# A change to a kernel

A Trainium2 kernel in raw Bass. Each change is traced through the code before it is run; then its result is given, and at the end why.

## The inputs

From the reference program:

~~~python
kernel_name = 'mk_xattn_ffn_d2_seqx_r8_87b434'
~~~

The reference program's inputs, by name, type and shape:

~~~text
x: float32 [32, 64, 512]
ctx_4096: float32 [32, 64, 512]
L0_xattn_Wq: float32 [512, 4096]
L0_xattn_bq: float32 [4096]
L0_xattn_Wkv: float32 [512, 2048]
L0_xattn_bkv: float32 [2048]
L0_xattn_Wo: float32 [4096, 512]
L0_xattn_bo: float32 [512]
L0_ffn_gate_w: float32 [512, 8]
L0_ffn_up_w: float32 [512, 1024]
L0_ffn_down_w: float32 [1024, 512]
L0_ffn_fc1_w: float32 [512, 256]
L0_ffn_fc2_w: float32 [256, 512]
L0_ffn_expert_w: float32 [256, 256]
L0_ffn_ln_gamma: float32 [512]
L0_ffn_ln_beta: float32 [512]
L1_xattn_wq: float32 [512, 512]
L1_xattn_wk: float32 [128, 512]
L1_xattn_wv: float32 [128, 512]
L1_xattn_wo: float32 [512, 512]
L1_xattn_ln_w: float32 [512]
L1_ffn_W_gate: float32 [512, 8]
L1_ffn_b_gate: float32 [8]
L1_ffn_W_e: float32 [8, 512, 512]
L1_ffn_b_e: float32 [8, 512]
~~~

## The kernel

This version passes the check below. Parts that the changes do not touch are left out, as marked.

~~~python
from contextlib import ExitStack
import concourse.bass as bass
from concourse import mybir
F32 = mybir.dt.float32
F16 = mybir.dt.float16
U32 = mybir.dt.uint32
ACT = mybir.ActivationFunctionType
ALU = mybir.AluOpType
AX = mybir.AxisListType
ds = bass.ds
P = 128
D = 512
KC = D // P
NTOK = 32 * 64
NT = NTOK // P
NC = 4
CH = NTOK // NC
TC = CH // P
BC = CH // 64
NG = 8
HG = 4
HD1 = 16
INT = 1024
LAT = 256
NE = 8
EPS = 1e-5
WS = 64.0
UN = 1.0 / WS
UN2 = UN * UN
PS = 64.0
SC0 = UN2 * P ** -0.5
# ... lines 32 to 44 stand in the diff
        def sem(name):
            return stack.enter_context(nc.semaphore(name))
        banks = [stack.enter_context(nc.psum_tensor(f"bank{i}", [P, 512], F32))[:, :] for i in range(8)]
        banks16 = [b.bitcast(F16) for b in banks]
        X = sb("X", NT * D, F32).rearrange("p (t d) -> p t d", t=NT)
        CT = sb("CT", NC * 2 * KC * CH).rearrange("p (c s k n) -> p c s k n", c=NC, s=2, k=KC)
        R1 = sb("R1", 16384)
        R2 = sb("R2", 21504)
        R3 = sb("R3", 4096, F32)
        AW = sb("AW", 10240)
        R4 = sb("R4", 13312)
        R5 = sb("R5", 1024, F32)
        yn = sb("yn", D, F32)
        ident = sb("ident", P)
        biases = sb("biases", 48, F32)
        lnwT = sb("lnwT", KC, F32)
        g0w = sb("g0w", 2 * KC * NE)
        g1w = sb("g1w", 2 * KC * NE)
# ... lines 63 to 74 left out
        def parts(region, off, k, n):
            return region[:, off:off + 2 * k * n].rearrange("p (s k n) -> p s k n", s=2, k=k)
        raw = R3.rearrange("p (s n) -> p s n", s=2)
        beb = R3.rearrange("p (e n) -> p e n", e=NE)
        xs = R4[:, 0:2048].rearrange("p (i s d) -> p i s d", i=2, s=2)
        XT = R1.rearrange("p (c s k n) -> p c s k n", c=NC, s=2, k=KC)
        GW = 10240
        WBq = [parts(R2, GW * i, KC, CH) for i in range(2)]
        WBkv = [parts(R2, GW * i + 4096, KC, 256) for i in range(2)]
        WBo = [parts(R2, GW * i + 6144, HG, D) for i in range(2)]
        qT = R4[:, 2048:6144].rearrange("p (s b h l) -> p s b h l", s=2, b=BC, h=HG)
        raw_q0 = R2[:, GW:GW + 4096].bitcast(F32)
        raw_kv0 = R2[:, GW + 4096:GW + 6144].bitcast(F32)
        raw_o0 = R2[:, GW + 6144:GW + 10240].bitcast(F32)
        kT = R4[:, 6144:7168].rearrange("p (s n) -> p s n", s=2)
        V = R4[:, 7168:9216].rearrange("p (b s d) -> p b s d", b=BC, s=2)
        oT = R4[:, 9216:13312].rearrange("p (s h n) -> p s h n", s=2, h=HG)
        Eb = AW[:, 0:2048].bitcast(F32).rearrange("p (k m) -> p k m", m=64)
# ... lines 93 to 98 stand in the diff
        T1 = parts(R4, 2048, KC, CH)
        xlT, eoT = parts(R4, 6144, 2, CH), parts(R4, 8192, 2, CH)
        rel = R4[:, 10240:12288].bitcast(F32).rearrange("p (i n) -> p i n", i=2)
        h32 = R4[:, 12288:13312].bitcast(F32)
        hT = parts(R1, 8192, INT // P, CH)
        gamb, betb = R5[:, 0:D], R5[:, D:2 * D]
        bob = R5[:, 0:D]
        We = [parts(R1 if e < 4 else R2, 4096 * (e % 4), KC, D) for e in range(NE)]
        Wq1, Wkv1, Wo1 = parts(AW, 0, KC, D), parts(AW, 4096, KC, 256), parts(AW, 6144, 4, D)
        T2 = [parts(R4, 2048, KC, P), parts(R4, 3072, KC, P)]
        qs = R4[:, 4096:6144].rearrange("p (h s d) -> p h s d", h=32, s=4)
        PT1 = R4[:, 4096:6144]
        ks = R4[:, 6144:7168].rearrange("p (g j s d) -> p g j s d", g=NG, j=2, s=4)
        qT1 = R4[:, 7168:9216].rearrange("p (b t l) -> p b t l", b=2, t=16)
        kT1 = R4[:, 9216:10240].rearrange("p (g n) -> p g n", g=NG)
        V1 = R4[:, 10240:10752].rearrange("p (b s n) -> p b s n", b=2, s=2)
# ... lines 115 to 121 left out
        raw_in = [sem("raw_in0"), sem("raw_in1")]
        x_in = [sem(f"x_in{c}") for c in range(NC)]
        const_in, gb_in, be_in, out_done = sem("const_in"), sem("gb_in"), sem("be_in"), sem("out_done")
        w_scaled, w_hi, w_lo = sem("w_scaled"), sem("w_hi"), sem("w_lo")
        w0_hi, w0_lo = sem("w0_hi"), sem("w0_lo")
        kv0_in, q0_in, o0_in, ctx0_in, bias_in = (sem(n) for n in ("kv0_in", "q0_in", "o0_in", "ctx0_in", "bias_in"))
        ctx_hi, ctx_lo = sem("ctx_hi"), sem("ctx_lo")
        id_zero, id_ready, bias_ready, bo_added = sem("id_zero"), sem("id_ready"), sem("bias_ready"), sem("bo_added")
        n_bn, n_mv, n_arg, n_ln, n_r0, n_a, n_a2, n_b, n_r = (sem("n_" + s) for s in "bn mv arg ln r0 a a2 b r".split())
        n_xn, n_hi, n_lo, n_turned, n_stored = (sem("n_" + s) for s in "xn hi lo turned stored".split())
        p_mm, p_hi, p_lo = sem("p_mm"), sem("p_hi"), sem("p_lo")
        s_mm, s_max, s_sub, s_exp, s_sum, s_rec, s_prob, s_phi, s_plo = (
            sem("s_" + s) for s in "mm max sub exp sum rec prob phi plo".split())
        t_mm, t_ev = sem("t_mm"), sem("t_ev")
        o_mm, o_hi, o_lo = sem("o_mm"), sem("o_hi"), sem("o_lo")
        y_mm, y_add = sem("y_mm"), sem("y_add")
        u_mm, u_rel, u_sq, u_hi, u_lo = (sem("u_" + s) for s in "mm rel sq hi lo".split())
        g_mm, g_top, g_sum = sem("g_mm"), sem("g_top"), sem("g_sum")
        f_mm, f_rt, f_y, f_t, f_g, f_b, f_add = (sem("f_" + s) for s in "mm rt y t g b add".split())
        y_bn, y_mv, y_arg, y_ln, y_r0, y_a, y_a2, y_b, y_r = (sem("y_" + s) for s in "bn mv arg ln r0 a a2 b r".split())
        a_q, a_qhi, a_qlo, a_kv, a_kvhi, a_klo, a_kdup = (sem("a_" + s) for s in "q qhi qlo kv kvhi klo kdup".split())
        a_tq, a_tqev, a_tk, a_tkev = (sem("a_" + s) for s in "tq tqev tk tkev".split())
        b_s, b_max, b_sub, b_exp, b_sum, b_rec, b_phi, b_plo = (
            sem("b_" + s) for s in "s max sub exp sum rec phi plo".split())
        b_t, b_tev, b_o, b_on, b_ohi, b_olo = (sem("b_" + s) for s in "t tev o on ohi olo".split())
        a_to, a_toev, a_y, a_add = (sem("a_" + s) for s in "to toev y add".split())
# ... lines 148 to 160 stand in the diff
                sp.dma_start(X[:, c * TC:(c + 1) * TC, :],
                             x[c * CH:(c + 1) * CH, :].rearrange("(t p) d -> p t d", p=P)).then_inc(x_in[c], 16)
            def piece(k, src, conv_before):
                w(sp, w_lo, conv_before)
                n = src.shape[1]
                sp.dma_start(raw[:, kp(k), 0:n], src).then_inc(raw_in[kp(k)], 16)
            def kp(k):
                return k[1] if isinstance(k, tuple) else k % 2
            cuts = ((0, 2048), (2048, 3072), (3072, 5120))
            sp.dma_start(raw_kv0, wB[0, :, 2048:3072]).then_inc(kv0_in, 16)
            sp.dma_start(raw[:, 1, :], ctxT[0]).then_inc(ctx0_in, 16)
            x_chunk(0)
            sp.dma_start(raw_q0, wB[0, :, 0:2048]).then_inc(q0_in, 16)
            sp.dma_start(biases, biasB).then_inc(bias_in, 16)
            x_chunk(1)
            piece(4, ctxT[1], 0)
            sp.dma_start(raw_o0, wB[0, :, 3072:5120]).then_inc(o0_in, 16)
            sp.dma_start(bob, bo.broadcast_to([P, D])).then_inc(const_in, 16)
            sp.dma_start(lnwT, lnw).then_inc(const_in, 16)
            sp.dma_start(bgb, bg.broadcast_to([P, NE])).then_inc(const_in, 16)
            for c in range(2, NC):
                x_chunk(c)
            sp.wait_ge(ctx_lo, 1)
            piece(5, ctxT[2], 0)
# ... lines 185 to 212 stand in the diff
            sp.wait_ge(out_done, 16 * NT)
        @block.gpsimd
        def _(pool):
            g = nc.gpsimd
            g.memset(ident, 0.0).then_inc(id_zero, 1)
            pool.wait_ge(id_zero, 1)
            g.affine_select(out=ident, in_=ident, compare_op=ALU.not_equal, fill=1.0, base=0,
                            pattern=[[-1, P]], channel_multiplier=1).then_inc(id_ready, 1)
            g.iota(iota8, pattern=[[1, NE]], base=0, channel_multiplier=0,
                   allow_small_or_imprecise_dtypes=True).then_inc(id_ready, 1)
            def split(conv, src, hi, lo, scale=WS, row_scale=None):
                if row_scale is None:
                    g.tensor_scalar(src, src, scale, 1.0, ALU.mult, ALU.mult).then_inc(w_scaled, 1)
                else:
                    for k in range(KC):
                        last = g.tensor_scalar(src[:, k * D:(k + 1) * D], src[:, k * D:(k + 1) * D],
                                               row_scale[:, k:k + 1], scale, ALU.mult, ALU.mult)
                    last.then_inc(w_scaled, 1)
                alone(pool, w_scaled, conv + 1)
                g.tensor_scalar(hi, src, 1.0, 1.0, ALU.mult, ALU.mult).then_inc(w_hi, 1)
                pool.wait_ge(w_hi, conv + 1)
                g.tensor_tensor(lo, src, hi, ALU.subtract).then_inc(w_lo, 1)
            def halves(region, off, total, start=0, n=None):
                n = total if n is None else n
                return region[:, off + start:off + start + n], region[:, off + total + start:off + total + start + n]
            FINE = 512
            def split_fine(conv, src, hi, lo, scale):
                n = src.shape[1]
                cuts = [slice(a, a + FINE) for a in range(0, n, FINE)]
                if scale is None:
                    pool.sem_inc(w_scaled, 1)
                else:
                    for q in cuts:
                        last = g.tensor_scalar(src[:, q], src[:, q], scale, 1.0, ALU.mult, ALU.mult)
                    last.then_inc(w_scaled, 1)
                    pool.wait_ge(w_scaled, conv + 1)
                for q in cuts:
                    last = g.tensor_scalar(hi[:, q], src[:, q], 1.0, 1.0, ALU.mult, ALU.mult)
                last.then_inc(w_hi, 1)
                pool.wait_ge(w_hi, conv + 1)
                for q in cuts:
                    last = g.tensor_tensor(lo[:, q], src[:, q], hi[:, q], ALU.subtract)
                last.then_inc(w_lo, 1)
            def landed(k):
                pool.wait_ge(raw_in[k % 2], 16 * (k // 2 - 1))
# ... lines 258 to 261 left out
            def group_piece(k, slot, arrivals, par, j):
                alone(pool, raw_in[slot], arrivals * 16)
                off, n = ((0, 2048), (4096, 1024), (6144, 2048))[j]
                hi, lo = halves(R2, GW * par + off, n)
                split(k, raw[:, slot, 0:n], hi, lo)
# ... lines 267 to 271 left out
            g.memset(V[64:P, :, 1, :], 0.0).then_inc(z_ready, 1)
            pool.wait_ge(z_ready, 1)
            pool.wait_ge(bias_in, 16)
            g.tensor_scalar(biases, biases, WS, 1.0, ALU.mult, ALU.mult).then_inc(bias_ready, 1)
# ... lines 276 to 278 left out
            for counted in (w_scaled, w_hi, w_lo):
                pool.sem_inc(counted, 3)
            pool.wait_ge(p_lo, 4)
            pool.wait_ge(o0_in, 16)
            split_fine(3, raw_o0, *halves(R2, 6144, 2048), WS)
            ctx_piece(4, 1)
            pool.wait_ge(const_in, 48)
            add_bo(0)
# ... lines 287 to 339 stand in the diff
                    if e > 1:
                        pool.wait_ge(e_acc, n * (NE - 1) + e - 1)
                    g.tensor_tensor(acc, acc, tmp[:, e % 2, :], ALU.add).then_inc(e_acc, 1)
                pool.wait_ge(e_acc, n * (NE - 1) + NE - 1)
                xt = X[:, ds(n, 1), :].rearrange("p a d -> p (a d)")
                g.tensor_tensor(xt, xt, acc, ALU.add).then_inc(x_done, 1)
            add_experts(0)
            with pool.Fori(1, NT) as n:
                add_experts(n)
        def newton(dve, s, k, n, sem_r0, sem_a, sem_a2, sem_b, sem_r):
            v_, r0, a_, b_, r_ = (s[:, m * k:(m + 1) * k] for m in (0, 2, 3, 4, 5))
            dve.wait_ge(sem_r0, n + 1)
            nc.vector.tensor_tensor(a_, v_, r0, ALU.mult).then_inc(sem_a, 1)
            dve.wait_ge(sem_a, n + 1)
            nc.vector.tensor_tensor(b_, a_, r0, ALU.mult).then_inc(sem_a2, 1)
            dve.wait_ge(sem_a2, n + 1)
            nc.vector.tensor_scalar(a_, b_, -0.5, 1.5, ALU.mult, ALU.add).then_inc(sem_b, 1)
            dve.wait_ge(sem_b, n + 1)
            nc.vector.tensor_tensor(r_, r0, a_, ALU.mult).then_inc(sem_r, 1)
# ... lines 359 to 381 left out
        def chunk_xn(dve, n, t, xt, buf):
            if t >= 2:
                dve.wait_ge(n_lo, n - 1)
            nc.vector.tensor_scalar(buf[:, t % 2, :], xt, cmv[:, t, 0:1], croot[:, 5 * TC + t:5 * TC + t + 1],
                                    ALU.subtract, ALU.mult).then_inc(n_xn, 1)
        def tile_lo(dve, n, par, src, turned=None):
            dve.wait_ge(n_hi, n + 1)
            w(dve, n_turned, n - 1 if turned is None else turned)
            nc.vector.tensor_tensor(xs[:, par, 1, :], src, xs[:, par, 0, :], ALU.subtract).then_inc(n_lo, 1)
        def tile_hi(act, n, par, src, turned=None):
            act.wait_ge(n_xn, n + 1)
            w(act, n_turned, n - 1 if turned is None else turned)
            nc.scalar.activation(xs[:, par, 0, :], src, ACT.Copy).then_inc(n_hi, 1)
        def tile_turn(pe, n, par, bank, stored):
            pe.wait_ge(n_lo, n + 1)
# ... lines 397 to 405 left out
        def norm_stats(dve, n, par, xt, rms=False):
# ... lines 407 to 411 left out
            nc.vector.tensor_scalar(s[:, 8:9], s[:, 7:8], 1.0 + EPS if rms else 1.0, EPS * EPS if rms else EPS,
                                    ALU.mult, ALU.add).then_inc(n_arg, 1)
        def norm_root(act, n, par):
            root(act, stat[:, 16 * par + 8:16 * par + 14], 1, n - 24, n_arg, n_ln, n_r0)
        def norm_apply(dve, n, par, xt, buf):
            s = stat[:, 16 * par:16 * par + 16]
            newton(dve, s[:, 8:14], 1, n - 24, n_r0, n_a, n_a2, n_b, n_r)
            nc.vector.tensor_scalar(buf, xt, s[:, 6:7], s[:, 13:14], ALU.subtract, ALU.mult).then_inc(n_xn, 1)
# ... lines 420 to 434 left out
        def _(pe):
# ... lines 436 to 448 left out
            def b_proj(s, c, par, j, place=None):
                n = s * 6 + (j if place is None else place)
                w(pe, p_lo, n - 1)
                if isinstance(s, int) and 0 < s < NC and j == 4:
                    pe.wait_ge(w_lo, s + 4)
                if j < 5:
                    W_ = WBq[par] if j < 4 else WBkv[par]
                    src = XT if j < 4 else CT
# ... lines 457 to 491 left out
            def b_out(s, par, t):
# ... lines 493 to 495 left out
                group3(banks[4 + t % 2], [(lambda p, h=h: oT[:, p, h, t * P:(t + 1) * P],
                                           lambda p, h=h: WBo[par][:, p, h, :]) for h in range(HG)], y_mm)
            def bank_read(c, q):
                kind, m = JOBS[q]
                if kind == UP:
                    pe.wait_ge(u_rel, c * 8 + m + 1)
                else:
                    pe.wait_ge(u_lo, c * 12 + q + 1)
            def ffn_job(c, q):
                kind, m = JOBS[q]
# ... lines 506 to 512 stand in the diff
                        mm = group3(banks[5][:, t * NE:(t + 1) * NE],
                                    [(lambda p, k=k: T1[:, p, k, t * P:(t + 1) * P],
                                      lambda p, k=k: Wg0[:, p, k, :]) for k in range(KC)], None)
                    mm.then_inc(g_mm, 1)
                    pe.wait_ge(u_lo, c * 12 + 4)
                group3(banks[q % 2], [(lambda p, k=k: wt[:, p, k, m * P:(m + 1) * P], lambda p, k=k: src[:, p, k, :])
                                      for k in range(n)], u_mm)
            def b_step(s, c, par, last, norm=None, split=None):
                def turn(t):
                    if norm is not None:
                        tile_turn(pe, norm + t, t % 2, 2 + t % 2, norm + t - 1)
                pe.wait_ge(p_lo, 6 if isinstance(s, int) and s == 0 else s * 6 + 5)
                b_scores(s, 0)
                b_scores(s, 1)
                if last:
                    for t in range(TC):
                        b_out(s - 1, par, t)
# ... lines 530 to 548 left out
                if split is not None:
                    pe.wait_ge(w_lo, split)
# ... lines 551 to 571 left out
            pe.wait_ge(z_ready, 1)
            for place, j in enumerate(FIRST):
# ... lines 574 to 580 left out
                b_proj(0, 0, 0, j, place)
                if place >= 4:
                    for t in (0, 1) if place == 4 else (2, 3):
                        tile_turn(pe, TC + t, t % 2, 2 + t % 2, TC + t - 1)
            pe.wait_ge(n_stored, 2 * TC)
            for s in range(NC):
# ... lines 587 to 593 stand in the diff
            def ffn_chunk(c, last):
                for q in range(12):
                    ffn_job(c, q)
                for t in range(TC):
                    if t >= 2:
                        pe.wait_ge(f_y, c * TC + t - 1)
# ... lines 600 to 606 stand in the diff
                                       for k in range(INT // P)], f_mm, (u_lo, c * 12 + 12) if t == 0 else None)
                    group3(banks[bf], [(lambda p, k=k: eoT[:, p, k, tt], lambda p, k=k: Wfc2[:, p, k, :])
                                       for k in range(2)], f_mm)
                    n = c * TC + NT + TC
                    if last and t == 0:
                        tile_turn(pe, 32, 0, 4, 32)
                    elif not last and t < 2:
                        for u in (2 * t, 2 * t + 1):
# ... lines 615 to 621 stand in the diff
            ffn_chunk(NC - 1, True)
            def project(n, ctx_t, tt):
                pe.wait_ge(n_stored, attn_turn(n) + 1)
                group3(banks[0], [(lambda p, k=k: tt[:, p, k, :], lambda p, k=k: Wq1[:, p, k, :]) for k in range(KC)], a_q)
                group3(banks[1][:, 0:256], [(lambda p, k=k: ctx_t(p, k), lambda p, k=k: Wkv1[:, p, k, :])
                                            for k in range(KC)], a_kv)
            def turn_q(n):
                pe.wait_ge(a_qlo, n + 1)
                for t in range(16):
                    bank, k = 4 + t // 8, t % 8
                    last = pe.transpose(banks16[bank][:, k * P:(k + 1) * P],
                                        qs[:, 2 * t:2 * t + 2].rearrange("p h s d -> p (h s d)"), ident)
                last.then_inc(a_tq, 1)
            def turn_k(n):
                pe.wait_ge(a_kdup, n + 1)
                for g in range(NG):
                    last = pe.transpose(banks16[6][:, g * P:(g + 1) * P], ks[:, g].rearrange("p j s d -> p (j s d)"), ident)
                last.then_inc(a_tk, 1)
            def scores(n, b):
# ... lines 641 to 648 left out
                for blk in range(16):
                    j, g = blk % 2, blk // 2
                    rows = slice(64 * j, 64 * j + 48)
# ... lines 652 to 663 left out
            def weigh_v(n, b):
# ... lines 665 to 667 left out
                for blk in range(16):
                    g = blk % NG
                    for p in range(2):
                        last = pe.matmul(banks[6][:, blk * 16:(blk + 1) * 16], PT1[:, blk * P:(blk + 1) * P],
                                         V1[:, b, p, g * 16:(g + 1) * 16], start=(p == 0), stop=(p == 1))
# ... lines 673 to 682 left out
                pe.wait_ge(a_toev, n + 1)
                group3(banks[0], [(lambda p, qu=qu: oT1[:, 2 * p + qu // 2, qu % 2, :], lambda p, qu=qu: Wo1[:, p, qu, :])
                                  for qu in range(4)], a_y)
            def gate(n, tt):
                pe.wait_ge(n_stored, ffn_turn(n) + 1)
                group3(banks[7][:, 0:NE], [(lambda p, k=k: tt[:, p, k, :], lambda p, k=k: Wg1[:, p, k, :])
# ... lines 689 to 695 stand in the diff
                                          for k in range(KC)], e_mm)
            def attn_step(n, buf, ctx_t):
                one, two, more = has(n, 1), has(n, 2), has(n, -1)
                scores(n, 0)
                if two:
                    expert(n - 2, 6, T2[buf])
                scores(n, 1)
                if two:
                    expert(n - 2, 7, T2[buf])
# ... lines 705 to 707 left out
                if one:
                    gate(n - 1, T2[1 - buf])
                    expert(n - 1, 0, T2[1 - buf])
# ... lines 711 to 726 left out
                if one:
                    expert(n - 1, 2 if more else 3, T2[1 - buf])
# ... lines 729 to 733 left out
                if one:
                    expert(n - 1, 3 if more else 4, T2[1 - buf])
                if more:
                    pe.wait_ge(b_on, n * 2 + 2)
                    turn_k(n + 1)
                output(n)
                if one and more:
                    expert(n - 1, 4, T2[1 - buf])
                if one:
# ... lines 743 to 756 stand in the diff
                    attn_step(i * 4 + k, k % 2, lambda p, kc, ch=ch, t=t: CT[:, ds(i + ch, 1), p, kc, t * P:(t + 1) * P]
                              .rearrange("p a n -> p (a n)"))
            for n in range(NT - 2, NT):
                attn_step(n, n % 2, ctx_tile(n + 1) if n < NT - 1 else None)
            n = NT - 1
            for e in (6, 7):
                expert(n - 1, e, T2[1 - n % 2])
            tile_turn(pe, ffn_stat(n), 0, 7, ffn_turn(n))
            gate(n, T2[n % 2])
            for e in range(NE):
                expert(n, e, T2[n % 2])
        @block.scalar
        def _(act):
# ... lines 770 to 773 left out
            def w0_part(dst, src):
                sc.activation(dst, src, ACT.Copy, scale=WS).then_inc(w0_hi, 1)
# ... lines 776 to 778 left out
            sc.activation(CT[:, 0, 0].rearrange("p k n -> p (k n)"), raw[:, 1, :], ACT.Copy).then_inc(ctx_hi, 1)
# ... lines 780 to 799 left out
            def b_step(s, g, gn, last, norm=None):
# ... lines 801 to 803 left out
                def hi(t):
# ... lines 805 to 905 left out
            act.wait_ge(y_mm, NG * NC * TC)
            def y_root(n):
                root(act, ystat[:, 8:14], 1, n, y_arg, y_ln, y_r0)
            def ffn_chunk(c, last):
                for q, (kind, m) in enumerate(JOBS):
                    act.wait_ge(u_mm, c * 12 + q + 1)
# ... lines 912 to 915 left out
                    else:
                        dst = (xlT if kind == FC1 else eoT)[:, 0, m, :]
                        sc.activation(dst, banks[q % 2], ACT.Copy, scale=UN).then_inc(u_hi, 1)
# ... lines 919 to 927 left out
                def store(t):
                    tile_store(act, n + t, 4 + t % 2, T1[:, :, :, t * P:(t + 1) * P].rearrange("p s k n -> p (s k) n"))
# ... lines 930 to 953 left out
            def expert(n, e):
                act.wait_ge(e_bias, n * NE + e + 1)
                if e == 0:
                    act.wait_ge(r_mask, n + 1)
                    w(act, x_done, n)
                dst = acc if e == 0 else tmp[:, e % 2, :]
                sc.activation(dst, tmp[:, e % 2, :], ACT.Relu, scale=msk[:, 16 + e:17 + e]).then_inc(e_rel, 1)
            def project_hi(n):
# ... lines 962 to 964 left out
                sc.activation(qs[:, :, 2, :], q, ACT.Copy).then_inc(a_qhi, 1)
# ... lines 966 to 1067 left out
        def _(dve):
# ... lines 1069 to 1073 left out
            def w0_rest(n, dst, src, hi):
                dve.wait_ge(w0_hi, n)
                v.scalar_tensor_tensor(out=dst, in0=src, scalar=WS, in1=hi, op0=ALU.mult, op1=ALU.subtract).then_inc(w0_lo, 1)
            w0_rest(1, WBkv[0][:, 1].rearrange("p k n -> p (k n)"), raw_kv0, WBkv[0][:, 0].rearrange("p k n -> p (k n)"))
            dve.wait_ge(ctx_hi, 1)
            v.tensor_tensor(CT[:, 0, 1].rearrange("p k n -> p (k n)"), raw[:, 1, :],
                            CT[:, 0, 0].rearrange("p k n -> p (k n)"), ALU.subtract).then_inc(ctx_lo, 1)
# ... lines 1081 to 1098 left out
            def lo(dst, src, bias, hi, done):
                v.scalar_tensor_tensor(out=dst, in0=src, scalar=bias, in1=hi, op0=ALU.add, op1=ALU.subtract).then_inc(done, 1)
            def proj_lo(s, g, j, place=None):
                dve.wait_ge(p_hi, s * 6 + (j if place is None else place) + 1)
# ... lines 1103 to 1113 left out
            def b_step(s, c, g, gn, last, norm=None):
# ... lines 1115 to 1135 left out
                def shift(hf):
# ... lines 1137 to 1141 left out
                    v.tensor_tensor(Eb[:, blocks(hf), :], S, wide(smx[:, blocks(hf)]), ALU.subtract).then_inc(s_sub, 1)
                def prob(hf):
# ... lines 1144 to 1150 left out
                    v.scalar_tensor_tensor(out=Eb[:, blocks(hf), :], in0=Eb[:, blocks(hf), :], scalar=PS,
                                           in1=wide(recs), op0=ALU.mult, op1=ALU.mult).then_inc(s_prob, 1)
                def plo(hf):
                    dve.wait_ge(s_phi, s * 2 + hf + 1)
                    v.tensor_tensor(PPb[:, blocks(hf), 1, :], Eb[:, blocks(hf), :], PPb[:, blocks(hf), 0, :],
                                    ALU.subtract).then_inc(s_plo, 1)
# ... lines 1157 to 1161 left out
                def add(s, c, t):
                    dve.wait_ge(y_mm, s * 4 + t + 1)
                    if isinstance(s, int) and s < NC:
                        dve.wait_ge(bo_added, s * TC + t + 1)
                    xt = x_tile(c * TC + t)
                    v.scalar_tensor_tensor(out=xt, in0=banks[4 + t % 2], scalar=UN2, in1=xt,
                                           op0=ALU.mult, op1=ALU.add).then_inc(y_add, 1)
                if last:
                    shift(0)
                    add(s - 1, c - 1, 0)
                    shift(1)
                    prob(0)
                    add(s - 1, c - 1, 1)
                    prob(1)
                    plo(0)
                    plo(1)
# ... lines 1178 to 1183 stand in the diff
                    xlo(1)
                    olo(0)
                    olo(1)
                    xnorm(2)
                    xnorm(3)
                    olo(2)
# ... lines 1190 to 1266 left out
            def y_norm(n):
                newton(dve, ystat[:, 8:14], 1, n, y_r0, y_a, y_a2, y_b, y_r)
                v.tensor_scalar(yn, yn, ystat[:, 6:7], ystat[:, 13:14], ALU.subtract, ALU.mult).then_inc(f_t, 1)
                dve.wait_ge(f_t, n + 1)
                v.tensor_tensor(yn, yn, gamb, ALU.mult).then_inc(f_g, 1)
# ... lines 1272 to 1276 left out
            def ffn_chunk(c, last):
                first = isinstance(c, int) and c == 0
                for q, (kind, m) in enumerate(JOBS):
# ... lines 1280 to 1300 left out
                    if kind == UP:
                        dve.wait_ge(u_rel, c * 8 + m + 1)
                        w(dve, u_lo, c * 12 + q)
                        v.tensor_tensor(h32, rel[:, m % 2, :], rel[:, m % 2, :], ALU.mult).then_inc(u_sq, 1)
                        dve.wait_ge(u_hi, c * 12 + q + 1)
                        v.tensor_tensor(hT[:, 1, m, :], h32, hT[:, 0, m, :], ALU.subtract).then_inc(u_lo, 1)
                    else:
                        dst = xlT if kind == FC1 else eoT
                        dve.wait_ge(u_hi, c * 12 + q + 1)
                        v.scalar_tensor_tensor(out=dst[:, 1, m, :], in0=banks[q % 2], scalar=UN,
                                               in1=dst[:, 0, m, :], op0=ALU.mult, op1=ALU.subtract).then_inc(u_lo, 1)
# ... lines 1312 to 1327 left out
                for t in range(TC):
                    n = c * TC + t
                    bd, bf = (6, 7) if t % 2 == 0 else (2, 3)
                    dve.wait_ge(f_mm, n * 2 + 2)
                    v.tensor_scalar(h32, banks[bf], rsum[:, t:t + 1], None, ALU.mult).then_inc(f_rt, 1)
                    dve.wait_ge(f_rt, n + 1)
                    v.scalar_tensor_tensor(out=yn, in0=banks[bd], scalar=UN, in1=h32, op0=ALU.mult, op1=ALU.add).then_inc(f_y, 1)
# ... lines 1335 to 1347 left out
            def mask_of(n):
                dve.wait_ge(r_mm, n + 1)
                v.scalar_tensor_tensor(out=lgt, in0=banks[7][:, 0:NE], scalar=UN, in1=bgb,
                                       op0=ALU.mult, op1=ALU.add).then_inc(r_lg, 1)
# ... lines 1352 to 1358 left out
                v.tensor_scalar(msk[:, 0:8], iota8, idxf[:, 0:1], 0.5, ALU.is_equal, ALU.mult).then_inc(r_m1, 1)
                v.tensor_scalar(msk[:, 8:16], iota8, idxf[:, 1:2], 0.5, ALU.is_equal, ALU.mult).then_inc(r_m2, 1)
# ... lines 1361 to 1364 left out
            def expert(n, e):
                dve.wait_ge(e_mm, n * NE + e + 1)
                if e == 2:
                    dve.wait_ge(e_rel, n * NE + 1)
                elif e > 2:
                    dve.wait_ge(e_acc, n * (NE - 1) + e - 2)
                else:
                    w(dve, e_acc, n * (NE - 1))
                v.scalar_tensor_tensor(out=tmp[:, e % 2, :], in0=banks[2 + e % 2], scalar=UN, in1=beb[:, e, :],
                                       op0=ALU.mult, op1=ALU.add).then_inc(e_bias, 1)
            def q_lo(n):
                dve.wait_ge(a_qhi, n + 1)
                v.tensor_tensor(qs[:, :, 1, :], banks[0].rearrange("p (h d) -> p h d", h=32), qs[:, :, 0, :],
                                ALU.subtract).then_inc(a_qlo, 1)
            def kv_lo(n):
# ... lines 1380 to 1388 left out
                v.tensor_copy(ks[:, :, 1, 0:3, :], ks[:, :, 0, 0:3, :]).then_inc(a_kdup, 1)
# ... lines 1390 to 1407 left out
            def probs_lo(n, b):
                dve.wait_ge(b_phi, n * 2 + b + 1)
                v.scalar_tensor_tensor(out=PP1[:, :, 1, :], in0=E1, scalar=PS, in1=PP1[:, :, 0, :],
                                       op0=ALU.mult, op1=ALU.subtract).then_inc(b_plo, 1)
            def out_scale(n, b):
                dve.wait_ge(b_o, n * 2 + b + 1)
                dve.wait_ge(b_rec, n * 2 + b + 1)
                v.tensor_tensor(on32.rearrange("p (k d) -> p k d", d=16), banks[6][:, 0:256].rearrange("p (k d) -> p k d", d=16),
                                wide(smx[:, 32:48], 16), ALU.mult).then_inc(b_on, 1)
            def out_lo(n, b):
                dve.wait_ge(b_ohi, n * 2 + b + 1)
                v.tensor_tensor(onh[:, b, 1, :], on32, onh[:, b, 0, :], ALU.subtract).then_inc(b_olo, 1)
            def attn_step(n):
# ... lines 1421 to 1471 left out
                v.scalar_tensor_tensor(out=xt, in0=banks[0], scalar=UN2, in1=xt, op0=ALU.mult, op1=ALU.add).then_inc(a_add, 1)
# ... lines 1473 to 1482 left out
            dve.wait_ge(be_in, 16)
# ... lines 1484 to 1492 left out
            for e in range(NE):
                expert(NT - 1, e)
def kernel(**inputs):
    import numpy as np
    import concourse.bacc as bacc
    from concourse.bass_utils import run_bass_kernel_spmd
    a = {k: np.asarray(v) for k, v in inputs.items()}
    def rows(m, k):
        return m.reshape(k, P, m.shape[1]).transpose(1, 0, 2).reshape(P, -1)
    ctx = a["ctx_4096"].reshape(NTOK, D)
    ctxT = np.stack([rows(ctx[c * CH:(c + 1) * CH].T, KC) for c in range(NC)])
    Wq, Wkv, Wo = a["L0_xattn_Wq"], a["L0_xattn_Wkv"], a["L0_xattn_Wo"]
    wB = np.stack([np.concatenate([
        rows(Wq[:, g * 512:(g + 1) * 512], KC),
        rows(np.concatenate([Wkv[:, g * P:(g + 1) * P], Wkv[:, 1024 + g * P:1024 + (g + 1) * P]], 1), KC),
        rows(Wo[g * 512:(g + 1) * 512], HG)], 1) for g in range(NG)])
# ... lines 1509 to 1532 stand in the diff
    return r.results[0]["out_0"].reshape(32, 64, D)
~~~

## The check

Each version is built for the chip and then run in the instruction-level simulator with its race detector on. The run must end, and the outputs must be finite and agree with the reference within bounds. A version can fail by a data race, a semaphore race, a deadlock, NaN or inf, wrong values, a read of memory that it has not written, or a refusal by the build. The simulator fills memory that was never written with NaN and refuses most reads of bytes that still belong to an earlier tile. The race detector takes semaphore waits and drains, with what follows from them, as order. Queue order serves between TensorE's matmuls and transposes, except in the row-tile case below; on another engine it does not order a compute instruction's write after an earlier compute instruction's read, whatever the distance. It also counts as data races, when nothing orders them, two engines on one PSUM bank and 32-partition quadrant, reads included; two matmuls from different row tiles of one tiling mode into one bank and quadrant; and two Pool instructions in which different Q7 cores both read or both write the same 16 partitions, the cores being counted from each operand's start partition. A wait on an engine's compute instruction covers its earlier compute instructions. Most reads of SBUF or PSUM bytes last written under another tensor's name are refused, padding included.

## Change 1, to the kernel above

~~~diff
--- before.py
+++ after.py
@@ -32,13 +32,14 @@
 SC1 = UN2 * HD1 ** -0.5
 UP, FC1, EX = "up", "fc1", "ex"
 JOBS = ((UP, 0), (UP, 1), (FC1, 0), (FC1, 1), (UP, 2), (EX, 0), (UP, 3), (EX, 1)) + tuple((UP, m) for m in range(4, 8))
-EXPERT_ORDER = (0, 1, 4, 5, 2, 3, 6, 7)
 PASSES = ((0, 0), (0, 1), (1, 0))
 FIRST = (4, 5, 0, 1, 2, 3)
 def w(eng, sem, value):
     if not (isinstance(value, int) and value <= 0):
         eng.wait_ge(sem, value)
-def build(nc, x, ctxT, wB, biasB, bo, up, down, small0, fc2, gam, bet, wq1, wkv1, wo1, lnw, we, be, bg, out):
+WQ, UP0, UP1, SMALL, DN0, DN1, FC2KV, WO = range(8)
+PIECES = (WQ, UP0, UP1, SMALL, DN0, DN1, FC2KV, WO, 8, 9, 12, 13, 10, 11, 14, 15)
+def build(nc, x, ctxT, wB, wX, biasB, bo, gam, bet, lnw, be, bg, w_split, out):
     with ExitStack() as stack:
         def sb(name, cols, dt=F16):
             return stack.enter_context(nc.sbuf_tensor(name, [P, cols], dt))[:, :]
@@ -93,6 +94,7 @@
         PPb = AW[:, 2048:4096].rearrange("p (k s m) -> p k s m", s=2, m=64)
         PTb = AW[:, 4096:6144]
         xnB = AW[:, 6144:8192].bitcast(F32).rearrange("p (i n) -> p i n", i=2)
+        staged = AW[:, 6144:10240]
         Wup, Wfc1 = parts(R2, 0, KC, INT), parts(R2, 8192, KC, LAT)
         Wdn, Wex, Wfc2 = parts(R2, 10240, INT // P, D), parts(R2, 18432, LAT // P, LAT), parts(R2, 19456, LAT // P, D)
         Wg0, Wg1 = parts(g0w, 0, KC, NE), parts(g1w, 0, KC, NE)
@@ -148,13 +150,21 @@
         r_mm, r_lg, r_top, r_idx, r_f, r_m1, r_m2, r_mask = (sem("r_" + s) for s in "mm lg top idx f m1 m2 mask".split())
         e_mm, e_bias, e_rel, e_acc, x_done = (sem(s) for s in "e_mm e_bias e_rel e_acc x_done".split())
         z_ready = sem("z_ready")
+        st_out = sem("st_out")
+        up_in, fc1_in, ex_in, dn_in, fc2_in = (sem(n) for n in ("up_in", "fc1_in", "ex_in", "dn_in", "fc2_in"))
+        wq_in, wkv_in, wo_in, g1_in = sem("wq_in"), sem("wkv_in"), sem("wo_in"), sem("g1_in")
+        we_in = [sem(f"we_in{e}") for e in range(NE)]
         waits_passed = sem("waits_passed")
         def alone(eng, sem_, value):
             eng.wait_ge(sem_, value)
             eng.sem_inc(waits_passed, 1)
         block = stack.enter_context(nc.Block())
         def conv_of_group(g, j):
-            return 4 + 3 * g + j
+            return 7 + j if g == 1 else 11 + 5 * (g - 2) + j
+        EX0, EXL = 10, 41
+        spare_conv = [EX0] + [11 + 10 * i + k for i in range(3) for k in (3, 4, 8, 9)] + [EXL + m for m in range(3)]
+        NX = len(spare_conv)
+        LAST_CONV = EXL + 3
         @block.sync
         def _(sp):
             def x_chunk(c):
@@ -185,28 +195,66 @@
             piece(6, ctxT[3], 5)
             for j, (a, b) in enumerate(cuts):
                 piece(7 + j, wB[1, :, a:b], 6 + j)
+            def spare(k, x, conv_before):
+                piece(k, wX[ds(x, 1)].rearrange("a p n -> (a p) n") if not isinstance(x, int) else wX[x], conv_before)
+            def store(x, conv):
+                sp.wait_ge(w_lo, conv + 1)
+                dst = w_split[ds(x, 1)].rearrange("a p n -> (a p) n") if not isinstance(x, int) else w_split[x]
+                sp.dma_start(dst, staged).then_inc(st_out, 16)
+            spare(EX0, 0, EX0 - 1)
             with sp.Fori(0, 3) as i:
                 for par in range(2):
-                    for j, (a, b) in enumerate(cuts):
-                        k = 3 * par + j
-                        piece((None, k % 2), wB[ds(i * 2 + 2 + par, 1), :, a:b].rearrange("a p n -> (a p) n"),
-                              i * 6 + 9 + k)
+                    for j in range(5):
+                        k = 5 * par + j
+                        slot, before = (None, (k + 1) % 2), i * 10 + (10 + k)
+                        if j < 3:
+                            a, b = cuts[j]
+                            piece(slot, wB[ds(i * 2 + 2 + par, 1), :, a:b].rearrange("a p n -> (a p) n"), before)
+                        else:
+                            spare(slot, i * 4 + (2 * par + j - 2), before)
+                        if j == 0:
+                            store(i * 4 + 2 * par, before)
+                        if j == 4:
+                            store(i * 4 + (2 * par + 1), before)
+            for m in range(3):
+                spare(EXL + m, NX - 3 + m, EXL + m - 1)
+                store(NX - 4 + m, EXL + m - 1)
+            store(NX - 1, LAST_CONV - 1)
+            sp.dma_start(R3, be.broadcast_to([P, NE * D])).then_inc(be_in, 16)
             sp.wait_ge(bo_added, NT)
             sp.dma_start(gamb, gam.broadcast_to([P, D])).then_inc(gb_in, 16)
             sp.dma_start(betb, bet.broadcast_to([P, D])).then_inc(gb_in, 16)
-            piece(28, up[:, 0:2048], 27)
-            piece(29, up[:, 2048:4096], 28)
-            piece(30, small0, 29)
-            piece(31, down[:, 0:2048], 30)
-            piece(32, down[:, 2048:4096], 33)
-            piece(33, fc2, 34)
-            piece(34, wq1, 35)
-            piece(35, wkv1, 36)
-            piece(36, wo1, 37)
-            for m, e in enumerate(EXPERT_ORDER):
-                piece(37 + m, we[e], 39 + m)
-            sp.wait_ge(w_lo, 48)
-            sp.dma_start(R3, be.broadcast_to([P, NE * D])).then_inc(be_in, 16)
+            def ready(piece_, start, n, region, off, total, sem_, at=0):
+                x = PIECES.index(piece_)
+                src = w_split[x].rearrange("p (s n) -> p s n", s=2)[:, :, start:start + n]
+                dst = region[:, off:off + 2 * total].rearrange("p (s n) -> p s n", s=2)[:, :, at:at + n]
+                sp.dma_start(dst, src).then_inc(sem_, 16)
+            def expert(e):
+                ready(8 + e, 0, 2048, R1 if e < 4 else R2, 4096 * (e % 4), 2048, we_in[e])
+            sp.wait_ge(st_out, 16 * NX)
+            sp.wait_ge(y_mm, 7 * 16)
+            ready(UP0, 0, 2048, R2, 0, 4096, up_in)
+            ready(UP1, 0, 2048, R2, 0, 4096, up_in, 2048)
+            ready(SMALL, 0, 1024, R2, 8192, 1024, fc1_in)
+            ready(SMALL, 1536, 32, g0w, 0, 32, ex_in)
+            ready(SMALL, 1568, 32, g1w, 0, 32, g1_in)
+            sp.wait_ge(y_mm, 8 * 16)
+            ready(SMALL, 1024, 512, R2, 18432, 512, ex_in)
+            ready(DN0, 0, 2048, R2, 10240, 4096, dn_in)
+            ready(DN1, 0, 2048, R2, 10240, 4096, dn_in, 2048)
+            ready(FC2KV, 0, 1024, R2, 19456, 1024, fc2_in)
+            ready(WQ, 0, 2048, AW, 0, 2048, wq_in)
+            ready(FC2KV, 1024, 1024, AW, 4096, 1024, wkv_in)
+            sp.wait_ge(n_lo, NT + TC)
+            ready(WO, 0, 2048, AW, 6144, 2048, wo_in)
+            expert(0)
+            expert(1)
+            sp.wait_ge(u_mm, 12 * NC)
+            expert(4)
+            expert(5)
+            sp.wait_ge(f_mm, 2 * NT)
+            for e in (2, 3, 6, 7):
+                expert(e)
             with sp.Fori(0, NT) as n:
                 sp.wait_ge(x_done, n + 1)
                 sp.dma_start(out[ds(n * P, P), :], X[:, ds(n, 1), :].rearrange("p a d -> p (a d)")).then_inc(out_done, 16)
@@ -287,53 +335,50 @@
             ctx_piece(5, 2)
             ctx_piece(6, 3)
             add_bo(1)
+            def spare_piece(conv, slot, arrivals, stored, row_scale=None):
+                alone(pool, raw_in[slot], arrivals * 16)
+                src, hi, lo = raw[:, slot, :], staged[:, 0:2048], staged[:, 2048:4096]
+                if row_scale is None:
+                    g.tensor_scalar(src, src, WS, 1.0, ALU.mult, ALU.mult).then_inc(w_scaled, 1)
+                else:
+                    for k in range(KC):
+                        last = g.tensor_scalar(src[:, k * D:(k + 1) * D], src[:, k * D:(k + 1) * D],
+                                               row_scale[:, k:k + 1], WS, ALU.mult, ALU.mult)
+                    last.then_inc(w_scaled, 1)
+                if stored is not None:
+                    alone(pool, st_out, stored * 16)
+                alone(pool, w_scaled, conv + 1)
+                g.tensor_scalar(hi, src, 1.0, 1.0, ALU.mult, ALU.mult).then_inc(w_hi, 1)
+                pool.wait_ge(w_hi, conv + 1)
+                g.tensor_tensor(lo, src, hi, ALU.subtract).then_inc(w_lo, 1)
             for j in range(3):
                 group_piece(7 + j, (7 + j) % 2, (7 + j) // 2 - 1, 1, j)
             add_bo(2)
             add_bo(3)
+            pool.wait_ge(n_lo, NT)
+            spare_piece(EX0, EX0 % 2, EX0 // 2 - 1, None, row_scale=lnwT)
             with pool.Fori(0, 3) as i:
                 for par in range(2):
                     pool.wait_ge(y_mm, i * 32 + 16 * (par + 1))
-                    for j in range(3):
-                        k = 3 * par + j
-                        group_piece(i * 6 + 10 + k, k % 2, i * 3 + 3 + k // 2 + 1, par, j)
-            pool.wait_ge(y_mm, 7 * 16)
-            for h in range(2):
-                landed(28 + h)
-                split(28 + h, raw[:, h, :], *halves(R2, 0, 4096, 2048 * h, 2048))
-            landed(30)
-            split(30, raw[:, 0, 0:1024], *halves(R2, 8192, 1024))
-            pool.wait_ge(y_mm, 8 * 16)
-            split(31, raw[:, 0, 1024:1536], *halves(R2, 18432, 512))
-            split(32, raw[:, 0, 1536:1568], *halves(g0w, 0, 32))
-            for h in range(2):
-                landed(31 + h)
-                split(33 + h, raw[:, (31 + h) % 2, :], *halves(R2, 10240, 4096, 2048 * h, 2048))
-            landed(33)
-            split(35, raw[:, 1, 0:1024], *halves(R2, 19456, 1024))
-            landed(34)
-            split(36, raw[:, 0, :], *halves(AW, 0, 2048), row_scale=lnwT)
-            landed(35)
-            split(37, raw[:, 1, 0:1024], *halves(AW, 4096, 1024))
-            split(38, raw[:, 1, 1024:1056], *halves(g1w, 0, 32))
-            landed(36)
-            pool.wait_ge(n_lo, NT + TC)
-            split(39, raw[:, 0, :], *halves(AW, 6144, 2048))
-            for m, e in enumerate(EXPERT_ORDER):
-                if m == 2:
-                    pool.wait_ge(u_mm, 12 * NC)
-                if m == 4:
-                    pool.wait_ge(g_mm, NC)
-                    g.memset(ks[:, :, :, 3, :], 0.0).then_inc(z_ready, 1)
-                    g.memset(qs[:, :, 3, :], 0.0).then_inc(z_ready, 1)
-                    pool.wait_ge(f_mm, 2 * NT)
-                    pool.wait_ge(n_lo, 2 * NT + 1)
-                    pool.wait_ge(z_ready, 3)
-                    pool.wait_ge(w_lo, 44)
-                    g.memset(V1[64:P, :, 1, :], 0.0).then_inc(z_ready, 1)
-                    pool.wait_ge(z_ready, 4)
-                landed(37 + m)
-                split(40 + m, raw[:, (37 + m) % 2, :], *halves(R1 if e < 4 else R2, 4096 * (e % 4), 2048))
+                    for j in range(5):
+                        k = 5 * par + j
+                        conv, slot, arrivals = i * 10 + (11 + k), (k + 1) % 2, i * 5 + ((11 + k) // 2 - 1)
+                        if j < 3:
+                            group_piece(conv, slot, arrivals, par, j)
+                        else:
+                            spare_piece(conv, slot, arrivals, i * 4 + (2 * par + j - 2))
+            for m in range(3):
+                conv = EXL + m
+                spare_piece(conv, conv % 2, conv // 2 - 1, NX - 3 + m)
+            pool.wait_ge(u_mm, 12 * NC)
+            pool.wait_ge(g_mm, NC)
+            g.memset(ks[:, :, :, 3, :], 0.0).then_inc(z_ready, 1)
+            g.memset(qs[:, :, 3, :], 0.0).then_inc(z_ready, 1)
+            pool.wait_ge(f_mm, 2 * NT)
+            pool.wait_ge(n_lo, 2 * NT + 1)
+            pool.wait_ge(z_ready, 3)
+            g.memset(V1[64:P, :, 1, :], 0.0).then_inc(z_ready, 1)
+            pool.wait_ge(z_ready, 4)
             def add_experts(n):
                 for e in range(1, NE):
                     pool.wait_ge(e_rel, n * NE + e + 1)
@@ -506,7 +551,7 @@
                 if q >= 2:
                     bank_read(c, q - 2)
                 if isinstance(c, int) and c == 0 and kind != UP:
-                    pe.wait_ge(w_lo, 31 if kind == FC1 else 33)
+                    pe.wait_ge(*((fc1_in, 16) if kind == FC1 else (ex_in, 32)))
                 wt, src, n = {UP: (Wup, T1, KC), FC1: (Wfc1, T1, KC), EX: (Wex, xlT, 2)}[kind]
                 if q == 5:
                     for t in range(TC):
@@ -587,7 +632,7 @@
                 b_step(s, s, 0, False, (s + 2) * TC if s < 2 else None, conv_of_group(1, 2) + 1 if s == NC - 1 else None)
             with pe.Fori(0, 3) as i:
                 for k in range(8):
-                    split = i * 6 + (conv_of_group(2 + k // NC, 2) + 1) if k % NC == NC - 1 else None
+                    split = i * 10 + (conv_of_group(2 + k // NC, 2) + 1) if k % NC == NC - 1 else None
                     b_step(i * 8 + (NC + k), k % NC, 1 - k // NC, False, None, split)
             for s in range(28, 32):
                 b_step(s, s % NC, 1, s == 31, NT if s == 31 else None)
@@ -600,7 +645,8 @@
                     bd, bf = (6, 7) if t % 2 == 0 else (2, 3)
                     tt = slice(t * P, (t + 1) * P)
                     if t == 0 and isinstance(c, int):
-                        pe.wait_ge(w_lo, 36)
+                        pe.wait_ge(dn_in, 32)
+                        pe.wait_ge(fc2_in, 16)
                     if t == 0:
                         pe.wait_ge(u_lo, c * 12 + 11)
                     group3(banks[bd], [(lambda p, k=k: hT[:, p, k, tt], lambda p, k=k: Wdn[:, p, k, :])
@@ -615,7 +661,7 @@
                             tile_turn(pe, n + u, u % 2, 4 + u % 2, n + (u - 1))
                 if not last:
                     pe.wait_ge(n_stored, n + TC)
-            pe.wait_ge(w_lo, 30)
+            pe.wait_ge(up_in, 32)
             ffn_chunk(0, False)
             with pe.Fori(1, NC - 1) as c:
                 ffn_chunk(c, False)
@@ -689,7 +735,7 @@
                                            for k in range(KC)], r_mm)
             def expert(n, e, tt):
                 if isinstance(n, int) and n == 0:
-                    pe.wait_ge(w_lo, 41 + EXPERT_ORDER.index(e))
+                    pe.wait_ge(we_in[e], 16)
                 if not (isinstance(n, int) and n == 0 and e < 2):
                     pe.wait_ge(e_bias, n * NE + e - 1 if e > 0 else n * NE)
                 group3(banks[2 + e % 2], [(lambda p, k=k: tt[:, p, k, :], lambda p, k=k: We[e][:, p, k, :])
@@ -743,14 +789,14 @@
                     expert(n - 1, 5, T2[1 - buf])
             def ctx_tile(n):
                 return lambda p, k: CT[:, n // TC, p, k, (n % TC) * P:(n % TC + 1) * P]
-            pe.wait_ge(w_lo, 40)
+            for arrived in (wq_in, wkv_in, wo_in, g1_in):
+                pe.wait_ge(arrived, 16)
             project(0, ctx_tile(0), T2[1])
             pe.wait_ge(z_ready, 4)
             turn_q(0)
             turn_k(0)
             for n in range(2):
                 attn_step(n, n % 2, ctx_tile(n + 1))
-            pe.wait_ge(w_lo, 48)
             with pe.Fori(0, 3) as i:
                 for k in range(2, 6):
                     ch, t = (k + 1) // TC, (k + 1) % TC
@@ -1178,6 +1224,7 @@
                     add(s - 1, c - 1, 2)
                     add(s - 1, c - 1, 3)
                     chunk_newton(dve, norm // TC)
+                    dve.wait_ge(st_out, 16 * NX)
                     xnorm(0)
                     xnorm(1)
                     xlo(0)
@@ -1509,24 +1556,25 @@
     biasB = np.concatenate([a["L0_xattn_bq"].reshape(32, P).T, a["L0_xattn_bkv"].reshape(16, P).T], 1)
     wo1 = a["L1_xattn_wo"].T.reshape(NG, 2, 2, HD1, D)
     wo1 = wo1.transpose(0, 3, 2, 1, 4).reshape(P, 4 * D)
+    up, down = rows(a["L0_ffn_up_w"], KC), rows(a["L0_ffn_down_w"], INT // P)
+    small = np.concatenate([rows(a["L0_ffn_fc1_w"], KC), rows(a["L0_ffn_expert_w"], 2), rows(a["L0_ffn_gate_w"], KC),
+                            rows(a["L1_ffn_W_gate"], KC), np.zeros((P, 448), np.float32)], 1)
+    fc2kv = np.concatenate([rows(a["L0_ffn_fc2_w"], 2),
+                            rows(np.concatenate([a["L1_xattn_wk"], a["L1_xattn_wv"]], 0).T, KC)], 1)
+    whole = [rows(a["L1_xattn_wq"].T, KC), up[:, 0:2048], up[:, 2048:4096], small, down[:, 0:2048], down[:, 2048:4096],
+             fc2kv, wo1] + [rows(a["L1_ffn_W_e"][e], KC) for e in range(NE)]
+    wX = np.stack([whole[p] for p in PIECES])
     arrays = {
-        "x": a["x"].reshape(NTOK, D), "ctxT": ctxT, "wB": wB, "biasB": biasB,
+        "x": a["x"].reshape(NTOK, D), "ctxT": ctxT, "wB": wB, "wX": wX, "biasB": biasB,
         "bo": a["L0_xattn_bo"].reshape(1, D),
-        "up": rows(a["L0_ffn_up_w"], KC), "down": rows(a["L0_ffn_down_w"], INT // P),
-        "small0": np.concatenate([rows(a["L0_ffn_fc1_w"], KC), rows(a["L0_ffn_expert_w"], 2),
-                                  rows(a["L0_ffn_gate_w"], KC)], 1),
-        "fc2": rows(a["L0_ffn_fc2_w"], 2),
         "gam": a["L0_ffn_ln_gamma"].reshape(1, D), "bet": a["L0_ffn_ln_beta"].reshape(1, D),
-        "wq1": rows(a["L1_xattn_wq"].T, KC),
-        "wkv1": np.concatenate([rows(np.concatenate([a["L1_xattn_wk"], a["L1_xattn_wv"]], 0).T, KC),
-                                rows(a["L1_ffn_W_gate"], KC)], 1),
-        "wo1": wo1, "lnw": a["L1_xattn_ln_w"].reshape(KC, P).T,
-        "we": np.stack([rows(a["L1_ffn_W_e"][e], KC) for e in range(NE)]),
+        "lnw": a["L1_xattn_ln_w"].reshape(KC, P).T,
         "be": a["L1_ffn_b_e"].reshape(1, NE * D), "bg": a["L1_ffn_b_gate"].reshape(1, NE),
     }
     arrays = {"in_" + k: np.ascontiguousarray(v) for k, v in arrays.items()}
     nc = bacc.Bacc("TRN2", target_bir_lowering=False, num_devices=1)
     args = [nc.dram_tensor(k, v.shape, mybir.dt.from_np(v.dtype), kind="ExternalInput").ap() for k, v in arrays.items()]
+    args.append(nc.dram_tensor("w_split", (len(PIECES), P, 4096), F16, kind="Internal").ap())
     args.append(nc.dram_tensor("out_0", (NTOK, D), F32, kind="ExternalOutput").ap())
     build(nc, *args)
     r = run_bass_kernel_spmd(nc, [arrays], core_ids=[0])
~~~

### Trace

1. The hunks in order.
- Header: `EXPERT_ORDER` goes. `PIECES` (16 entries), `wX` and the DRAM scratch `w_split` arrive.
- Views: `staged = AW[:, 6144:10240]`, over `xnB`.
- Semaphores: `st_out`, one or more per weight, `we_in[0..7]`. Conversions are renumbered, with EX0=10, EXL=41, NX=16, LAST_CONV=44.
- sync: spare pieces and stores are interleaved with the group pieces. R3 (`be`) loads earlier, and `ready` loads fill R1, R2, AW, g0w and g1w.
- gpsimd: `spare_piece` is added, the late splits are removed, the memsets are kept.
- tensor: `w_lo` waits become per-weight waits, and `pe.wait_ge(w_lo, 48)` before the attention loop is removed.
- vector: `dve.wait_ge(st_out, 16 * NX)` before `xnorm(0)`.
- Host: `small` is 1024+512+32+32+448 = 2048 columns, and `fc2kv` is 1024+1024 = 2048.

2. Conversion numbers. `pool.sem_inc(counted, 3)` stands for 0..2, o0 is 3, contexts are 4..6, group 1 is 7..9, EX0 is 10, the loop runs 11+10i+k up to 40, and the tail is 41..43. `spare_conv` is 10,14,15,19,20,24,25,29,30,34,35,39,40,41,42,43, which is 16 entries and matches `PIECES`.

3. Do slot arrivals match? Slot 0 takes pieces 4,6,8,10. Piece 10 is arrival 4, and 10//2-1 = 4. Piece 11 is in slot 1, arrival 4, and `i * 5 + ((11 + k) // 2 - 1)` gives 4. For i=1, k=4, piece 25 gives 5+6 = 11, and slot 1 holds 5,7..25, which is 11. Piece 43: 43//2-1 = 20, and 5..43 is 20. Refills wait for `w_lo` >= piece-1, so the previous user of that slot has been converted.

4. Can the store protocol lock up? i=0: piece 11 is issued, then store(0) waits for `w_lo` 11 (conversion 10). At k=4 piece 15 is issued, then store(1) waits for 15 (conversion 14). Conversion 15 waits for `st_out` 2*16, which store(1) provides. At k=5 piece 16 is issued and store(2) waits for 16. At k=9 store(3) waits for 20 (conversion 19). i=1, k=0: store(4) waits for 21, conversion 20. Last trip, k=9: store(11) waits for 40, conversion 39. Tail: store(12) waits for 41, then 13, 14, 15 wait for 42, 43, 44. Each wait has a supplier issued earlier, and only one store is in flight because each spare conversion waits for the previous store.

5. Does `staged` overwrite live `xnB`? Pool waits `n_lo` NT=16, the count of all first-layer norm tiles, and `n_lo` follows `n_hi`, so both readers are done. The next vector write to `xnB` is behind `st_out` 256. Pool's remaining conversions need only `y_mm` up to 96, so step s=31 does not block them.

6. Group weights at the PE. Group 2's last piece is 13, wait 14. Group 3: 11+5+2 = 18, wait 19. i=2, k=7: 20+19 = 39, covering conversion 38, group 7's last piece. These agree.

7. `ready` destinations. UP0/UP1 go to R2[0:8192] with total 4096 and at=0 or 2048, as `halves` placed them. fc1 goes to 8192, Wex to 18432, down to 10240, fc2 to 19456. All lie inside the half freed by `y_mm` 112 or 128. DRAM reads follow `sp.wait_ge(st_out, 16 * NX)`. The Trainium skill's DMA page requires waiting for the full completion count before a dependent DMA, and that wait does so. R3 is refilled after `w_lo` 44, when every raw read is done.

8. Pool memsets. The removed `pool.wait_ge(w_lo, 44)` also ordered the V1 memset, which starts at partition 64, after earlier Pool work. `pool.wait_ge(z_ready, 3)` waits for the qs memset, and a wait on an engine's compute instruction covers its earlier compute instructions, conversion 43 included. `u_mm` 48, `g_mm` 4 and `f_mm` 32 still guard the R4 bytes.

9. FFN waits at the PE: `up_in` 32, `fc1_in` 16, `ex_in` 32 (g0w and Wex), `dn_in` 32, `fc2_in` 16. Each equals the sum of its DMAs. Before `project(0, ...)` come wq, wkv, wo and g1.

10. Expert loads. Destinations of 4 and 5 are R2[0:8192], after `u_mm` 48. Those of 2, 3, 6, 7 come after `f_mm` 32, when hT and Wdn are dead. The overwrites are ordered; the reads remain.

11. Which PE reads wait on `we_in`? `expert` waits only under `if isinstance(n, int) and n == 0`. Token tile 0 is spread over steps: `attn_step(1)` runs `expert(n - 1, ...)` for e = 0 up to 5, with n-1 = 0 a Python int. Experts 6 and 7 of tile 0 come from `if two: expert(n - 2, 6, T2[buf])` and `expert(n - 2, 7, ...)`, first true at step 2.

12. Is step 2 static? `for n in range(2): attn_step(...)` covers 0 and 1 only. Step 2 is in `with pe.Fori(0, 3) as i:` with `attn_step(i * 4 + k, ...)`, k=2. There n-2 is a loop-register expression, so `isinstance(n, int)` is false and no wait is emitted. The same holds for every later trip, and the static tail has n-2 = 12 or 13, not 0. So `we_in[6]` and `we_in[7]` are never waited on. The old `pe.wait_ge(w_lo, 48)` just before this loop covered exactly these two.

13. Could something else order them? The DMAs for e = 2, 3, 6, 7 are issued in that order on the sync queue; the last PE waits are on `we_in[2..5]`. Per the skill's DMA page, completion is not FIFO per issuing engine, and 6 and 7 are issued after 2 and 3 anyway. Sync's later waits are on `x_done`, and `out_done` feeds only sync. `be_in` belongs to an earlier DMA. `e_bias`, `e_rel` and `e_acc` come from engines that never wait on the two loads. The left-out lines are unchanged and cannot name the new `we_in`.

14. Result: the DMA writes to R2[8192:16384] (We[6], We[7]) are unordered with PE reads of those bytes in step 2. In practice the data may have landed by then, so values may come out right, but between these loads and these PE reads the detector accepts only waits and drains, with what follows from them, as order. The missing edge holds on every schedule. No deadlock or build refusal was found, so the forecast is a data race on the weights of experts 6 and 7.

Verdict before the run: it fails with a data race (chance of passing: 4 in 100).

### Result

The version failed with a data race.

~~~text
RaceCondition: Single-core race (core 0)
READ(R2) without proper synchronization with prior op WRITE(R2) that updates we_in6 to 16, but this READ only waited on we_in6 >= 0. The prior op is SDMA packets on HWDGE queue of SP (qSPDynamicHW) engines 0,1,2,3,4,5,6,7,8,9,10,11,12,13,14,15 (#89 on engine 0).
Prior Instruction I-250 :  SP DMACopy out=[dt.float16@R2_set+8192:[[21504, 128], [1, 4096]]] in=[dt.float16@w_split_set+7340032:[[4096, 128], [1, 4096]]] queue=qSPDynamicHW mode=Copy oob_is_err=True cce_op=AluOpType.bypass single_packet=False ant_dge_precooked=True  update:S[we_in6]+=16
Current Instruction I-7090 :  PE Matmult wait:S[e_bias]>=R[PE_tmp_7087] out=[dt.float32@bank2_set:[[512, 128], [1, 512]]] in=[dt.float16@R2_set+8192:[[21504, 128], [1, 512]], dt.float16@R4_set+2048:[[13312, 128], [1, 128]]] start_tensor_calc=True stop_tensor_calc=False tile_size=(128, 128) tile_position=(0, 0) 
~~~

## Trying a fix

Step 12 found it: I-7090 reads `We[6]` at R2+8192 while I-250, which updates `we_in6` to 16, is unordered; PE waited only for >= 0. The same slip leaves `we_in[7]` unwaited. PE needs both waits before its `Fori`, where one pair covers every later trip.

~~~diff
--- before.py
+++ after.py
@@ -798,4 +798,6 @@
             for n in range(2):
                 attn_step(n, n % 2, ctx_tile(n + 1))
+            for e in (6, 7):
+                pe.wait_ge(we_in[e], 16)
             with pe.Fori(0, 3) as i:
                 for k in range(2, 6):
~~~

Each of the two semaphores gets one DMA increment of 16, so waiting for 16 orders the whole load before step 2 and all later reads of experts 6 and 7. Sync issues both loads after `f_mm` 32, before any wait on `x_done`, so no cycle arises. Experts 0 to 5 already wait. The remaining risk is a race in the later loop or tail that this stop hid; those lines look unchanged in their ordering. Chance of passing: 91 in 100.

The patched version passed the check.

The run confirms that the two waits are enough for this check, with values in bounds and no second fault behind the race; it was not run on a chip. It is a cure: PE is held until both loads have landed. It gives up some possible overlap, since `scores` of step 2, and expert 6 for the load of expert 7, could have started earlier. "Experts 0 to 5 already wait" partly guesses: the call for expert 1 is left out.

## Why change 1 failed

The deciding rule rests on the Trainium skill's DMA page: only the full completion count means that a load has landed, so a reader must be ordered behind that count, by its own wait or by what follows from another's. Before the change, `pe.wait_ge(w_lo, 48)` stood ahead of the register loop and covered all eight expert weights, so the guard in `expert` did no harm. A chip has the same missing order and would multiply stale bytes if a load were late; whether it would be late is not run.

The trace in hindsight. Step 12 decided it, with step 11 supplying that tile 0 reaches experts 6 and 7 only at step 2. Recounting the 16 conversions, the arrivals 4, 11 and 20, the waits 14, 19 and 39, and the stores up to 44 confirms them. One slip is in step 7: "All lie inside the half freed by `y_mm` 112 or 128". `fc2` covers R2[19456:21504], while the second half ends at 20480, so its last 1024 columns lie outside; no printed group view uses them, so no hazard from them shows in the printed lines. The refill rule in step 3 has one harmless exception: `piece(5, ctxT[2], 0)` refills slot 1 behind `sp.wait_ge(ctx_lo, 1)`, not behind a `w_lo` count. Step 11's "e = 0 up to 5" rests partly on left-out lines, as the call for expert 1 is not printed. The pass of the patched version settles the doubts on stores, slots and memsets for the check only.

To carry over. When one shared wait before a register loop is replaced by waits inside a helper guarded by `isinstance(n, int)`, list for each new semaphore the first read of its data and check that the guard lets this call wait, or that another wait on the semaphore stands ahead of the read; software-pipelined calls such as `n - 2` can have their first real trip inside the loop.
